# A change to a kernel

A Trainium2 kernel in Tile. Each change is traced through the code before it is run; then its result is given, and at the end why.

## The inputs

From the reference program:

~~~python
kernel_name = 'mk_decoder_postln_d1_seqx_r2_0a5fe8'
~~~

The reference program's inputs, by name, type and shape:

~~~text
x: float32 [16, 256, 512]
ctx_1024: float32 [16, 256, 512]
L0_attn_norm_w: float32 [512]
L0_attn_in_proj_w: float32 [2320, 512]
L0_attn_conv_w: float32 [1280, 4]
L0_attn_conv_b: float32 [1280]
L0_attn_dt_bias: float32 [16]
L0_attn_A_log: float32 [16]
L0_attn_D: float32 [16]
L0_attn_ssm_norm_w: float32 [1024]
L0_attn_out_proj_w: float32 [512, 1024]
L0_attn_post_norm_w: float32 [512]
L0_attn_gate_w: float32 [1376, 512]
L0_attn_up_w: float32 [1376, 512]
L0_attn_down_w: float32 [512, 1376]
L0_xattn_Wq: float32 [512, 512]
L0_xattn_bq: float32 [512]
L0_xattn_Wk: float32 [512, 512]
L0_xattn_bk: float32 [512]
L0_xattn_Wv: float32 [512, 512]
L0_xattn_bv: float32 [512]
L0_xattn_Wo: float32 [512, 512]
L0_xattn_bo: float32 [512]
L0_ffn_w1: float32 [2048, 512]
L0_ffn_b1: float32 [2048]
L0_ffn_w2: float32 [512, 2048]
L0_ffn_b2: float32 [512]
~~~

## The kernel

This version passes the check below. Parts that the changes do not touch are left out, as marked.

~~~python
from contextlib import ExitStack
import concourse.bass as bass
import concourse.tile as tile
from concourse import mybir
from concourse.masks import make_identity
from concourse._compat import with_exitstack
F32 = mybir.dt.float32
F16 = mybir.dt.float16
F8 = mybir.dt.float8e4
AF = mybir.ActivationFunctionType
ALU = mybir.AluOpType
AX = mybir.AxisListType
PSUM = bass.MemoryType.PSUM
DRAM = bass.MemoryType.DRAM
D = 512
DI = 1024
NH = 16
E_IN = 2320
INTER = 1376
FT = (INTER + 127) // 128
HF = 2048
WS = 64.0
INV = 1.0 / WS
GRID = 24576.0
A_MIN = -120.0
@with_exitstack
def decoder(ctx: ExitStack, tc: tile.TileContext, T, out, nb=16, dbg=None, parts="ABC"):
    nc = tc.nc
    act = nc.scalar.activation
    vec = nc.vector
    pool = nc.gpsimd
    mm = nc.tensor.matmul
    NT = nb * 256
    const = ctx.enter_context(tc.tile_pool(name="const", bufs=1))
    dram = ctx.enter_context(tc.tile_pool(name="dram", bufs=1, space=DRAM))
    rows = ctx.enter_context(tc.tile_pool(name="drows", bufs=4, space=DRAM))
    ident = const.tile([128, 128], F32, name="ident")
    make_identity(nc, ident)
    tri = const.tile([128, 256], F32, name="tri")
# ... lines 40 to 42 left out
    ones = const.tile([128, 128], F32, name="ones")
    pool.memset(ones, 1.0)
    mhalf = const.tile([128, 4], F32, name="mhalf")
    pool.memset(mhalf, -0.5)
    def bcast(ap, p):
        return bass.AP(tensor=ap.tensor, offset=ap.offset, ap=[[0, p]] + [list(d) for d in ap.ap])
    def vecload(name, cols):
        t = const.tile([128, cols], F32, name=f"v_{name}")
        nc.sync.dma_start(out=t, in_=T[name])
        return t
    def scaled(src, cols, name):
        t = const.tile([128, cols], F32, name=name)
        vec.tensor_scalar(t, src, WS, None, ALU.mult)
        return t
    def split_w(hi, lo, src, k, c0, c1, stage, scale):
        n = min(128, src.shape[0] - k * 128)
        st = stage.tile([128, 1024], F32, name="wst")
        w = c1 - c0
        nc.sync.dma_start(out=st[:n, :w], in_=src[k * 128:k * 128 + n, c0:c1])
        sc = scale if isinstance(scale, float) else scale[:n, k:k + 1]
        act(hi[:n, k, c0:c1], st[:n, :w], AF.Copy, scale=sc)
        vec.scalar_tensor_tensor(lo[:n, k, c0:c1], st[:n, :w], sc, hi[:n, k, c0:c1],
                                 ALU.mult, ALU.subtract)
    def rsqrt(dst, src, n, mul, eps):
        pool.tensor_scalar(dst, src, mul, eps, ALU.mult, ALU.add)
        pool.tensor_tensor(dst, dst, mhalf[:, :n], ALU.pow)
    def mm3(ps, ah, al, bh, bl, first, last):
        mm(ps, ah, bh, start=first, stop=False)
        mm(ps, ah, bl, start=False, stop=False)
        mm(ps, al, bh, start=False, stop=last)
    h1d = dram.tile([NT, D], F32, name="h1d")
    u2d = dram.tile([2, NT, D], F16, name="u2d")
    x1d = dram.tile([NT, D], F32, name="x1d")
    if "A" in parts:
        with ExitStack() as es:
            wp = es.enter_context(tc.tile_pool(name="wA", bufs=1))
            stg = es.enter_context(tc.tile_pool(name="stA", bufs=2))
            wk = es.enter_context(tc.tile_pool(name="wkA", bufs=2))
            sm = es.enter_context(tc.tile_pool(name="smA", bufs=2))
            ps = es.enter_context(tc.tile_pool(name="psA", bufs=2, space=PSUM))
# ... lines 83 to 87 left out
            cws = const.tile([128, 10, 4], F32, name="cws")
# ... lines 89 to 91 left out
            dtb = const.tile([128, 2, NH], F32, name="dtb")
            aexp = const.tile([128, 2, NH], F32, name="aexp")
# ... lines 94 to 96 left out
            aneg = const.tile([128, 2, NH], F32, name="aneg")
# ... lines 98 to 100 left out
            amod = const.tile([128, 2, NH], F32, name="amod")
            vec.tensor_scalar(amod, aneg, -1e30, None, ALU.max)
            gmask = const.tile([128, 384], F32, name="gmask")
            vec.tensor_copy(gmask[:, 0:256], tri)
            vec.tensor_copy(gmask[:, 256:384], tri[:, 0:128])
            wih = wp.tile([128, 4, E_IN], F16, name="wih")
            wil = wp.tile([128, 4, E_IN], F16, name="wil")
            for c0, c1 in ((1024, 2048), (2048, 2320), (0, 1024)):
                for k in range(4):
                    split_w(wih, wil, T["in_proj_wT"], k, c0, c1, stg, nws)
            woh = wp.tile([128, 8, D], F16, name="woh")
            wol = wp.tile([128, 8, D], F16, name="wol")
            for k in range(8):
                split_w(woh, wol, T["out_proj_wT"], k, 0, D, stg, sws)
            for b in range(nb):
                tok = slice(b * 256, b * 256 + 256)
                xb = wk.tile([128, 2, D], F32, name="xb")
                nc.sync.dma_start(out=xb, in_=T["x"][tok].rearrange("(j p) d -> p j d", p=128))
                ss = sm.tile([128, 2], F32, name="ss")
                junk = wk.tile([128, D], F32, name="junk", bufs=1)
                for j in range(2):
                    act(junk, xb[:, j], AF.Square, accum_out=ss[:, j:j + 1])
                r = sm.tile([128, 2], F32, name="r")
                rsqrt(r, ss, 2, 1.0 / D, 1e-6)
                ut = wk.tile([128, 2, 2, D], F16, name="ut", bufs=1)
                uT = wk.tile([128, 2, 4, 256], F16, name="uT")
# ... lines 127 to 133 left out
                uh, ul = uT[:, 0], uT[:, 1]
                pdt = ps.tile([128, 2, NH], F32, name="pdt", tag="sm", bufs=1)
# ... lines 136 to 140 left out
                v = sm.tile([128, 2, NH], F32, name="v")
                vec.scalar_tensor_tensor(v, pdt, INV, dtb, ALU.mult, ALU.add)
                ev = sm.tile([128, 2, NH], F32, name="ev")
                act(ev, v, AF.Abs)
                act(ev, ev, AF.Exp, scale=-1.0)
                uu = sm.tile([128, 2, NH], F32, name="uu")
                vec.tensor_scalar(uu, ev, 1.0, None, ALU.add)
                ln = sm.tile([128, 2, NH], F32, name="ln")
                act(ln, uu, AF.Ln)
                dm = sm.tile([128, 2, NH], F32, name="dm")
                vec.tensor_scalar(dm, uu, -1.0, 1e-30, ALU.add, ALU.max)
                rc = sm.tile([128, 2, NH], F32, name="rc")
# ... lines 153 to 157 left out
                dt = sm.tile([128, 2, NH], F32, name="dt")
                vec.scalar_tensor_tensor(dt, v, 0.0, ln, ALU.max, ALU.add)
                aa = sm.tile([128, 2, 2, NH], F32, name="aa")
                at = sm.tile([128, 2, NH], F32, name="at")
                vec.scalar_tensor_tensor(at, dt, 1.0, aneg, ALU.min, ALU.mult)
                am = sm.tile([128, 2, NH], F32, name="am")
# ... lines 164 to 166 left out
                ag = sm.tile([128, 2, NH], F32, name="ag")
                vec.tensor_scalar(ag, at, GRID, None, ALU.add)
                vec.tensor_scalar(aa[:, :, 0], ag, GRID, None, ALU.subtract)
                vec.tensor_tensor(aa[:, :, 1], at, aa[:, :, 0], ALU.subtract)
                pcs = ps.tile([128, 2, 2 * NH], F32, name="pcs", tag="sm", bufs=1)
                aaf = aa.rearrange("p j s h -> p j (s h)")
                mm(pcs[:, 0], tri[:, 0:128], aaf[:, 0], start=True, stop=True)
                mm(pcs[:, 1], tri[:, 0:128], aaf[:, 1], start=True, stop=False)
                mm(pcs[:, 1], ones, aaf[:, 0], start=False, stop=True)
                nhi = sm.tile([128, 2, NH], F32, name="nhi")
                vec.tensor_scalar(nhi, pcs[:, :, 0:NH], -1.0, None, ALU.mult)
                wsc = sm.tile([128, 2, NH], F32, name="wsc")
                act(wsc, pcs[:, :, NH:2 * NH], AF.Exp, scale=-1.0)
                vec.tensor_tensor(wsc, wsc, dt, ALU.mult)
                prw = ps.tile([2 * NH, 256], F32, name="prw", tag="sm", bufs=1)
                mm(prw, aaf[:, 0], tri, start=True, stop=False)
                mm(prw[:, 128:256], aaf[:, 1], tri[:, 0:128], start=False, stop=True)
                rw = sm.tile([2 * NH, 2, 256], F32, name="rw", bufs=1)
                vec.tensor_copy(rw[:, 0], prw)
                act(rw[:, 1], prw, AF.Exp)
                rd = rows.tile([2 * NH, 256], F32, name="rd")
                nc.sync.dma_start(out=rd[0:NH], in_=rw[0:NH, 0])
                nc.sync.dma_start(out=rd[NH:2 * NH], in_=rw[NH:2 * NH, 1])
                hiBs = []
                for hh in range(4):
                    hiB = wk.tile([128, 4, 256], F32, name="hiB", bufs=5)
                    nc.sync.dma_start(out=hiB, in_=bcast(rd[hh * 4:hh * 4 + 4], 128))
                    hiBs.append(hiB)
                elB = wk.tile([128, 8, 256], F32, name="elB", bufs=1)
                rde = rd[NH:2 * NH].rearrange("(i e) t -> e i t", e=2)
                for e in range(2):
                    nc.sync.dma_start(out=elB[e * 64:e * 64 + 64], in_=bcast(rde[e], 64))
                xcs = []
                bc = wk.tile([128, 2, 256], F32, name="bc")
                for mp in (8, 4, 5, 6, 7):
                    pm = ps.tile([128, 2, 256], F32, name="pm", tag="mm", bufs=3)
                    for q in range(2):
                        m = mp * 2 + q
                        for k in range(4):
                            mm3(pm[:, q], wih[:, k, m * 128:m * 128 + 128],
                                wil[:, k, m * 128:m * 128 + 128], uh[:, k], ul[:, k],
                                k == 0, k == 3)
                    acc = wk.tile([128, 2, 256], F32, name="acc")
                    for q in range(2):
                        c = mp * 2 + q - 8
                        act(acc[:, q], pm[:, q], AF.Identity, scale=cws[:, c, 3:4], bias=cb[:, c:c + 1])
                        for s in range(1, 4):
                            vec.scalar_tensor_tensor(acc[:, q, s:], pm[:, q, :256 - s],
                                                     cws[:, c, 3 - s:4 - s], acc[:, q, s:],
                                                     ALU.mult, ALU.add)
                    if mp == 8:
                        dst = bc
                    else:
                        dst = wk.tile([128, 2, 256], F32, name="xc", bufs=5)
                        xcs.append(dst)
                    act(dst, acc, AF.Silu)
                szs = []
                for mp in range(4):
                    pm = ps.tile([128, 2, 256], F32, name="pm", tag="mm", bufs=3)
                    for q in range(2):
                        m = mp * 2 + q
                        for k in range(4):
                            mm3(pm[:, q], wih[:, k, m * 128:m * 128 + 128],
                                wil[:, k, m * 128:m * 128 + 128], uh[:, k], ul[:, k],
                                k == 0, k == 3)
                    sz = wk.tile([128, 2, 256], F32, name="sz", bufs=6)
                    act(sz, pm, AF.Silu, scale=INV)
                    szs.append(sz)
                pg = ps.tile([128, 384], F32, name="pg", tag="t", bufs=2)
                mm(pg[:, 0:256], bc[:, 0, 0:128], bc[:, 1], start=True, stop=True)
                mm(pg[:, 256:384], bc[:, 0, 128:256], bc[:, 1, 128:256], start=True, stop=True)
                gm = wk.tile([128, 384], F32, name="gm", bufs=1)
                vec.tensor_tensor(gm, pg, gmask, ALU.mult)
                xss = []
                for gq in range(2):
                    xs = wk.tile([128, 2, 512], F32, name="xs", bufs=2)
                    xss.append(xs)
                    for j in range(2):
                        pt = ps.tile([128, 4, 128], F32, name="pt", tag="t", bufs=2)
                        for q in range(4):
                            nc.tensor.transpose(pt[:, q], xcs[gq * 2 + q // 2][:, q % 2, j * 128:j * 128 + 128], ident)
                        w = wsc[:, j, gq * 8:gq * 8 + 8].unsqueeze(2).broadcast_to([128, 8, 64])
                        vec.tensor_tensor(
                            xs[:, j].rearrange("p (h d) -> p h d", d=64),
                            pt.rearrange("p a (h d) -> p (a h) d", d=64), w, ALU.mult)
                gTs = []
                sq = wk.tile([128, 2, 256], F32, name="sq", bufs=1)
                for i2 in range(4):
                    py = ps.tile([128, 2, 256], F32, name="py", tag="y", bufs=2)
                    hiB = hiBs[i2]
                    for q in range(2):
                        ee = wk.tile([128, 2, 384], F32, name="ee", bufs=4)
                        for e in range(2):
                            h = i2 * 4 + q * 2 + e
                            for j in range(2):
                                tj = slice(j * 128, j * 128 + 128)
                                pool.tensor_scalar(ee[:, e, j * 256:j * 256 + 128], hiB[:, q * 2 + e, tj],
                                                   nhi[:, j, h:h + 1], 0.0, ALU.add, ALU.min)
                            act(ee[:, e, 128:256], hiB[:, q * 2 + e, 128:256], AF.Exp,
                                bias=nhi[:, 0, h:h + 1])
                        ed = ee.rearrange("p e (j t) -> p e j t", t=128)[:, :, 0:3:2]
                        act(ed, ed, AF.Exp)
                        vec.tensor_tensor(ee, ee, gm.unsqueeze(1).broadcast_to([128, 2, 384]), ALU.mult)
                        for e in range(2):
                            h = i2 * 4 + q * 2 + e
                            pp = slice(e * 64, e * 64 + 64)
                            hc = slice((h % 8) * 64, (h % 8) * 64 + 64)
                            mm(py[pp, q], xss[h // 8][:, 0, hc], ee[:, e, 0:256], start=True, stop=False)
                            mm(py[pp, q, 128:256], xss[h // 8][:, 1, hc], ee[:, e, 256:384],
                               start=False, stop=True)
                    t1 = wk.tile([128, 2, 256], F32, name="t1")
                    vec.tensor_tensor(t1, py, elB[:, i2 * 2:i2 * 2 + 2], ALU.mult)
                    for q in range(2):
                        i = i2 * 2 + q
                        vec.scalar_tensor_tensor(t1[:, q], xcs[i2][:, q], dsk[:, i:i + 1], t1[:, q],
                                                 ALU.mult, ALU.add)
                    g = wk.tile([128, 2, 256], F32, name="g")
                    vec.scalar_tensor_tensor(g.rearrange("p a t -> p (a t)"),
                                             t1.rearrange("p a t -> p (a t)"), WS,
                                             szs[i2].rearrange("p a t -> p (a t)"),
                                             ALU.mult, ALU.mult)
                    gT = wk.tile([128, 2, 2, 256], F16, name="gT", bufs=6)
                    gTs.append(gT)
                    gh = gT[:, 0]
                    act(gh, g, AF.Copy)
                    vec.tensor_tensor(gT[:, 1], g, gh, ALU.subtract)
                    if i2 == 0:
                        pool.tensor_tensor(sq, g, g, ALU.mult)
                    else:
                        g2 = wk.tile([128, 2, 256], F32, name="g2", bufs=1)
                        pool.tensor_tensor(g2, g, g, ALU.mult)
                        pool.tensor_tensor(sq, sq, g2, ALU.add)
                pss = ps.tile([128, 2], F32, name="pss", tag="sm", bufs=1)
# ... lines 300 to 303 left out
                ssg = sm.tile([128, 2], F32, name="ssg")
                vec.tensor_copy(ssg, pss)
                rg = sm.tile([128, 2], F32, name="rg")
                rsqrt(rg, ssg, 2, 1.0 / (DI * WS * WS), 1e-6)
                pool.tensor_scalar(rg, rg, INV * INV, None, ALU.mult)
                h1 = wk.tile([128, 2, D], F32, name="h1", bufs=1)
                ss2 = sm.tile([128, 2], F32, name="ss2")
                for j in range(2):
                    tj = slice(j * 128, j * 128 + 128)
                    po = ps.tile([128, D], F32, name="po", tag="mm", bufs=3)
                    for k in range(8):
                        mm3(po, gTs[k // 2][:, 0, k % 2, tj], gTs[k // 2][:, 1, k % 2, tj], woh[:, k], wol[:, k], k == 0, k == 7)
                    vec.scalar_tensor_tensor(h1[:, j], po, rg[:, j:j + 1], xb[:, j], ALU.mult, ALU.add)
                    act(junk, h1[:, j], AF.Square, accum_out=ss2[:, j:j + 1])
                nc.sync.dma_start(out=h1d[tok].rearrange("(j p) d -> p j d", p=128), in_=h1)
                r2 = sm.tile([128, 2], F32, name="r2")
                rsqrt(r2, ss2, 2, 1.0 / D, 1e-6)
                u2 = wk.tile([128, 2, 2, D], F16, name="u2", bufs=1)
# ... lines 322 to 327 left out
                if dbg is not None:
                    nc.sync.dma_start(out=dbg["h1"][tok].rearrange("(j p) d -> p j d", p=128), in_=h1)
    NB2 = max(1, nb // 2)
    def layer_norm(sm, dst, src):
        st = sm.tile([128, 6], F32, name="bnst")
        vec.bn_stats(st, src)
        mv = sm.tile([128, 2], F32, name="bnmv")
        vec.bn_aggr(mv, st)
        rs = sm.tile([128, 2], F32, name="lnrs")
        rsqrt(rs[:, 0:1], mv[:, 1:2], 1, 1.0, 1e-5)
        vec.scalar_tensor_tensor(rs[:, 1:2], mv[:, 0:1], -1.0, rs[:, 0:1], ALU.mult, ALU.mult)
        act(dst, src, AF.Identity, scale=rs[:, 0:1], bias=rs[:, 1:2])
    if "M" in parts:
        with ExitStack() as es:
            wp = es.enter_context(tc.tile_pool(name="wM", bufs=1))
            stg = es.enter_context(tc.tile_pool(name="stM", bufs=2))
            wk = es.enter_context(tc.tile_pool(name="wkM", bufs=2))
            sm = es.enter_context(tc.tile_pool(name="smM", bufs=4))
            ps = es.enter_context(tc.tile_pool(name="psM", bufs=2, space=PSUM))
            pw = vecload("post_norm_w", 4)
            pws = scaled(pw, 4, "pws")
            wgh = wp.tile([128, 4, INTER], F16, name="wgh")
            wgl = wp.tile([128, 4, INTER], F16, name="wgl")
            wuh = wp.tile([128, 4, INTER], F16, name="wuh")
            wul = wp.tile([128, 4, INTER], F16, name="wul")
            for c0, c1 in ((0, 688), (688, INTER)):
# ... lines 354 to 356 left out
            wdh = wp.tile([128, FT, D], F16, name="wdh")
            wdl = wp.tile([128, FT, D], F16, name="wdl")
            for k in range(FT):
                split_w(wdh, wdl, T["down_wT"], k, 0, D, stg, WS)
            for b in range(NB2):
                tok = slice(b * 512, b * 512 + 512)
                uT = wk.tile([128, 2, 4, 512], F16, name="uTm")
                for i in range(2):
                    nc.sync.dma_start(out=uT[:, i], in_=u2d[i, tok], transpose=True)
                xb = wk.tile([128, 4, D], F32, name="xbm")
                hb = wk.tile([128, 4, D], F32, name="hbm")
# ... lines 368 to 371 left out
                hT = wk.tile([128, 2, FT, 512], F16, name="hT")
                for m in range(FT):
                    n = min(128, INTER - m * 128)
                    mc = slice(m * 128, m * 128 + n)
                    pgt = ps.tile([128, 512], F32, name="pgt", tag="g", bufs=3)
                    pup = ps.tile([128, 512], F32, name="pup", tag="u", bufs=3)
# ... lines 378 to 380 left out
                    sg = wk.tile([128, 512], F32, name="sg")
                    act(sg[:n], pgt[:n], AF.Silu, scale=INV)
                    hh = wk.tile([128, 512], F32, name="hh")
# ... lines 384 to 386 left out
                for j in range(4):
                    tj = slice(j * 128, j * 128 + 128)
                    pd = ps.tile([128, D], F32, name="pd", tag="d", bufs=2)
# ... lines 390 to 397 left out
    if "C" in parts:
        src1 = T["x1in"] if "x1in" in T else x1d
        with ExitStack() as es:
            wp = es.enter_context(tc.tile_pool(name="wC", bufs=1))
            stg = es.enter_context(tc.tile_pool(name="stC", bufs=2))
            wk = es.enter_context(tc.tile_pool(name="wkC", bufs=1))
            sm = es.enter_context(tc.tile_pool(name="smC", bufs=4))
            ps = es.enter_context(tc.tile_pool(name="psC", bufs=1, space=PSUM))
            qd = es.enter_context(tc.tile_pool(name="qd", bufs=2, space=DRAM))
            SC = float(1.0 / (32.0 ** 0.5))
            W = {}
            for nme in ("Wk", "Wv", "Wq", "Wo"):
                hi = wp.tile([128, 4, D], F16, name=nme + "h")
                lo = wp.tile([128, 4, D], F16, name=nme + "l")
# ... lines 412 to 414 left out
            w1h = wp.tile([128, 4, HF], F16, name="w1h")
            w1l = wp.tile([128, 4, HF], F16, name="w1l")
            for c0 in (0, 1024):
                for k in range(4):
                    split_w(w1h, w1l, T["w1T"], k, c0, c0 + 1024, stg, WS)
            w2q = wp.tile([128, 16, D], F8, name="w2q")
            for k in range(16):
                st = stg.tile([128, 1024], F32, name="wst")
# ... lines 423 to 428 left out
            bvb = wp.tile([128, D], F32, name="bvb")
            nc.sync.dma_start(out=bvb, in_=bcast(T["bv"], 128))
            bob = wp.tile([128, D], F32, name="bob")
            nc.sync.dma_start(out=bob, in_=bcast(T["bo"], 128))
            b2b = wp.tile([128, D], F32, name="b2b")
            nc.sync.dma_start(out=b2b, in_=bcast(T["b2"], 128))
            b2q = wp.tile([128, D], F16, name="b2q")
            vec.tensor_copy(b2q, b2b, saturate=False)
            NST = 2
            qst = [wp.tile([98, NH, 256], F16, name=f"qst{i}") for i in range(NST)]
            kst = [wp.tile([98, NH, 256], F16, name=f"kst{i}") for i in range(NST)]
            for i in range(NST):
                pool.memset(kst[i][96:98], 1.0)
            def split_T(src, hi_lo, xT, j):
                vec.tensor_copy(hi_lo[:, 0], src)
                pool.tensor_tensor(hi_lo[:, 1], src, hi_lo[:, 0], ALU.subtract)
                for i in range(2):
                    nc.sync.dma_start(out=xT[:, i, :, j * 128:j * 128 + 128], in_=hi_lo[:, i], transpose=True)
            for b in range(NB2):
                tok = slice(b * 512, b * 512 + 512)
                x1 = wk.tile([128, 4, D], F32, name="x1", bufs=1)
                nc.sync.dma_start(out=x1, in_=src1[tok].rearrange("(j p) d -> p j d", p=128))
                cT = wk.tile([128, 2, 4, 512], F16, name="cT")
                for k in range(4):
                    cf = wk.tile([128, 512], F32, name="cf", bufs=2)
# ... lines 454 to 456 left out
                xT = wk.tile([128, 2, 4, 512], F16, name="xT", tag="xT")
                for j in range(4):
                    hl = wk.tile([128, 2, D], F16, name="hl", bufs=2)
                    split_T(x1[:, j], hl, xT, j)
                kd = qd.tile([2, D, 512], F16, name="kd")
                qqd = qd.tile([2, D, 512], F16, name="qqd")
                for nme, aT, bia, sc, dd in (("Wk", cT, bks, INV, kd), ("Wq", xT, bqs, SC * INV, qqd)):
                    wh, wl = W[nme]
                    for m in range(4):
                        pp = ps.tile([128, 512], F32, name="pp", tag="mm", bufs=2)
# ... lines 467 to 469 left out
                        qf = wk.tile([128, 512], F32, name="qf", bufs=2)
                        vec.tensor_scalar(qf, pp, sc, bia[:, m:m + 1], ALU.mult, ALU.add)
                        qh = wk.tile([128, 2, 512], F16, name="qh", bufs=2)
# ... lines 473 to 475 left out
                vv = wk.tile([128, 4, D], F32, name="vv")
                for j in range(4):
                    tj = slice(j * 128, j * 128 + 128)
                    pp = ps.tile([128, 512], F32, name="pp", tag="mm", bufs=2)
# ... lines 480 to 482 left out
                aT = wk.tile([128, 2, 4, 512], F16, name="aT")
                for s in range(2):
# ... lines 485 to 491 left out
                    mx = sm.tile([128, 2, NH], F32, name="mx", bufs=2)
                    nm = sm.tile([128, 2, NH], F32, name="nm", bufs=2)
                    su = sm.tile([128, 2, NH], F32, name="su", bufs=2)
                    pnm = ps.tile([NH, 256], F32, name="pnm", tag="av", bufs=2)
                    for j in range(2):
                        tj = slice(j * 128, j * 128 + 128)
                        for h4 in range(4):
                            sc4 = ps.tile([128, 4, 256], F32, name="sc4", tag="sc", bufs=2)
# ... lines 500 to 504 left out
                            for h in range(4):
                                hh = h4 * 4 + h
                                jk = wk.tile([128, 256], F16, name="jk", bufs=2)
# ... lines 508 to 512 left out
                    nr = sm.tile([NH, 2, 256], F16, name="nr", bufs=2)
                    act(nr[:, 0], pnm, AF.Copy)
                    vec.tensor_tensor(nr[:, 1], pnm, nr[:, 0], ALU.subtract)
                    nrd = rows.tile([2, NH, 256], F16, name="nrd")
                    nc.sync.dma_start(out=nrd.rearrange("i h t -> h i t"), in_=nr)
                    nc.sync.dma_start(out=qs[96:98], in_=nrd)
                    for h4 in range(4):
                        pa = ps.tile([128, 256], F32, name="pa", tag="av", bufs=2)
                        for j in range(2):
                            tj = slice(j * 128, j * 128 + 128)
                            st4 = ps.tile([128, 4, 256], F32, name="st4", tag="sc", bufs=2)
                            for h in range(4):
                                mm(st4[:, h], ks[:, h4 * 4 + h, tj], qs[:, h4 * 4 + h], start=True, stop=True)
                            pT = wk.tile([128, 4, 256], F32, name="pT", bufs=3)
# ... lines 527 to 532 left out
                xT2 = wk.tile([128, 2, 4, 512], F16, name="xT2", tag="xT")
                for j in range(4):
                    tj = slice(j * 128, j * 128 + 128)
                    pool.tensor_tensor(x1[:, j], x1[:, j], bob, ALU.add)
                    pp = ps.tile([128, 512], F32, name="pp", tag="mm", bufs=2)
# ... lines 538 to 541 left out
                    hl = wk.tile([128, 2, D], F16, name="hl", bufs=2)
# ... lines 543 to 545 left out
                hq = wk.tile([128, 16, 512], F8, name="hq")
                for m in range(16):
                    pp = ps.tile([128, 512], F32, name="pp", tag="mm", bufs=2)
# ... lines 549 to 552 left out
                for j in range(4):
                    tj = slice(j * 128, j * 128 + 128)
                    pp = ps.tile([128, 512], F32, name="pp", tag="mm", bufs=2)
                    for k in range(16):
                        mm(pp, hq[:, k, tj], w2q[:, k], start=(k == 0), stop=(k == 15))
                    oq = wk.tile([128, D], F16, name="oq", bufs=2)
# ... lines 559 to 566 left out
    def col(a, n):
        return f(a.reshape(n, 128).T)
# ... lines 569 to 596 left out
def kernel(**inputs):
# ... lines 598 to 602 left out
    T = {}
    for name, a in arrays.items():
        T[name] = nc.dram_tensor(name, a.shape, mybir.dt.from_np(a.dtype), kind="ExternalInput").ap()
    out = nc.dram_tensor("out", (4096, D), F32, kind="ExternalOutput").ap()
    with tile.TileContext(nc) as tc:
        decoder(tc, T, out, parts="AMC")
# ... lines 609 to 611 left out
~~~

## The check

Each version is built for the chip and then run in the instruction-level simulator with its race detector on. The run must end, and the outputs must be finite and agree with the reference within bounds. A version can fail by a data race, a semaphore race, a deadlock, NaN or inf, wrong values, a read of memory that it has not written, or a refusal by the build. The simulator fills memory that was never written with NaN and refuses most reads of bytes that still belong to an earlier tile. Tile gives a tile its slot at its first write; tiles of one tag take their slots in the order in which the code first writes them, while other ready work may be reordered; a deadlock over slots is found when the kernel is built.

## Change 1, to the kernel above

~~~diff
--- before.py
+++ after.py
@@ -1,4 +1,4 @@
-from contextlib import ExitStack
+from contextlib import ExitStack, nullcontext
 import concourse.bass as bass
 import concourse.tile as tile
 from concourse import mybir
@@ -56,7 +56,7 @@
         return t
     def split_w(hi, lo, src, k, c0, c1, stage, scale):
         n = min(128, src.shape[0] - k * 128)
-        st = stage.tile([128, 1024], F32, name="wst")
+        st = stage.tile([128, 512], F32, name="wst")
         w = c1 - c0
         nc.sync.dma_start(out=st[:n, :w], in_=src[k * 128:k * 128 + n, c0:c1])
         sc = scale if isinstance(scale, float) else scale[:n, k:k + 1]
@@ -103,16 +103,24 @@
             gmask = const.tile([128, 384], F32, name="gmask")
             vec.tensor_copy(gmask[:, 0:256], tri)
             vec.tensor_copy(gmask[:, 256:384], tri[:, 0:128])
+            lnd = const.tile([128, 2], F32, name="lnd")
+            pool.memset(lnd, 1.0)
+            dsk64 = scaled(dsk, 8, "dsk64")
             wih = wp.tile([128, 4, E_IN], F16, name="wih")
             wil = wp.tile([128, 4, E_IN], F16, name="wil")
-            for c0, c1 in ((1024, 2048), (2048, 2320), (0, 1024)):
-                for k in range(4):
-                    split_w(wih, wil, T["in_proj_wT"], k, c0, c1, stg, nws)
             woh = wp.tile([128, 8, D], F16, name="woh")
             wol = wp.tile([128, 8, D], F16, name="wol")
-            for k in range(8):
-                split_w(woh, wol, T["out_proj_wT"], k, 0, D, stg, sws)
-            for b in range(nb):
+            def weights_in():
+                for c0, c1 in ((2048, 2320), (1024, 1536), (0, 512), (1536, 2048), (512, 1024)):
+                    for k in range(4):
+                        split_w(wih, wil, T["in_proj_wT"], k, c0, c1, stg, nws)
+                for k in range(8):
+                    split_w(woh, wol, T["out_proj_wT"], k, 0, D, stg, sws)
+            S = [dict() for _ in range(nb)]
+            last = {"silu": None, "exp": None}
+            def after(key):
+                return tc.issue_after(last[key].ins) if last[key] is not None else nullcontext()
+            def norm(b):
                 tok = slice(b * 256, b * 256 + 256)
                 xb = wk.tile([128, 2, D], F32, name="xb")
                 nc.sync.dma_start(out=xb, in_=T["x"][tok].rearrange("(j p) d -> p j d", p=128))
@@ -123,7 +131,7 @@
                 r = sm.tile([128, 2], F32, name="r")
                 rsqrt(r, ss, 2, 1.0 / D, 1e-6)
                 ut = wk.tile([128, 2, 2, D], F16, name="ut", bufs=1)
-                uT = wk.tile([128, 2, 4, 256], F16, name="uT")
+                uT = wk.tile([128, 2, 4, 256], F16, name="uT", bufs=3)
                 for j in range(2):
                     act(ut[:, 0, j], xb[:, j], AF.Copy, scale=r[:, j:j + 1])
                     vec.scalar_tensor_tensor(ut[:, 1, j], xb[:, j], r[:, j:j + 1], ut[:, 0, j],
@@ -131,7 +139,9 @@
                     for i in range(2):
                         nc.sync.dma_start(out=uT[:, i, :, j * 128:j * 128 + 128], in_=ut[:, i, j],
                                           transpose=True)
-                uh, ul = uT[:, 0], uT[:, 1]
+                S[b]["u"] = (uT[:, 0], uT[:, 1])
+            def steps1(b):
+                uh, ul = S[b]["u"]
                 pdt = ps.tile([128, 2, NH], F32, name="pdt", tag="sm", bufs=1)
                 for j in range(2):
                     tj = slice(j * 128, j * 128 + 128)
@@ -142,11 +152,13 @@
                 vec.scalar_tensor_tensor(v, pdt, INV, dtb, ALU.mult, ALU.add)
                 ev = sm.tile([128, 2, NH], F32, name="ev")
                 act(ev, v, AF.Abs)
-                act(ev, ev, AF.Exp, scale=-1.0)
+                ln = sm.tile([128, 2, NH], F32, name="ln")
                 uu = sm.tile([128, 2, NH], F32, name="uu")
-                vec.tensor_scalar(uu, ev, 1.0, None, ALU.add)
-                ln = sm.tile([128, 2, NH], F32, name="ln")
-                act(ln, uu, AF.Ln)
+                with after("silu"):
+                    act(lnd[:, 1:2], lnd[:, 0:1], AF.Ln)
+                    act(ev, ev, AF.Exp, scale=-1.0)
+                    vec.tensor_scalar(uu, ev, 1.0, None, ALU.add)
+                    act(ln, uu, AF.Ln)
                 dm = sm.tile([128, 2, NH], F32, name="dm")
                 vec.tensor_scalar(dm, uu, -1.0, 1e-30, ALU.add, ALU.max)
                 rc = sm.tile([128, 2, NH], F32, name="rc")
@@ -157,7 +169,7 @@
                 vec.tensor_tensor(ln, ln, dm, ALU.add)
                 dt = sm.tile([128, 2, NH], F32, name="dt")
                 vec.scalar_tensor_tensor(dt, v, 0.0, ln, ALU.max, ALU.add)
-                aa = sm.tile([128, 2, 2, NH], F32, name="aa")
+                aa = sm.tile([128, 2, 2 * NH], F32, name="aa")
                 at = sm.tile([128, 2, NH], F32, name="at")
                 vec.scalar_tensor_tensor(at, dt, 1.0, aneg, ALU.min, ALU.mult)
                 am = sm.tile([128, 2, NH], F32, name="am")
@@ -166,136 +178,153 @@
                 vec.tensor_scalar(at, at, A_MIN, None, ALU.max)
                 ag = sm.tile([128, 2, NH], F32, name="ag")
                 vec.tensor_scalar(ag, at, GRID, None, ALU.add)
-                vec.tensor_scalar(aa[:, :, 0], ag, GRID, None, ALU.subtract)
-                vec.tensor_tensor(aa[:, :, 1], at, aa[:, :, 0], ALU.subtract)
+                vec.tensor_scalar(aa[:, :, 0:NH], ag, GRID, None, ALU.subtract)
+                vec.tensor_tensor(aa[:, :, NH:2 * NH], at, aa[:, :, 0:NH], ALU.subtract)
+                S[b]["aa"], S[b]["dt"] = aa, dt
+            def steps2(b):
+                aa, dt = S[b]["aa"], S[b]["dt"]
                 pcs = ps.tile([128, 2, 2 * NH], F32, name="pcs", tag="sm", bufs=1)
-                aaf = aa.rearrange("p j s h -> p j (s h)")
-                mm(pcs[:, 0], tri[:, 0:128], aaf[:, 0], start=True, stop=True)
-                mm(pcs[:, 1], tri[:, 0:128], aaf[:, 1], start=True, stop=False)
-                mm(pcs[:, 1], ones, aaf[:, 0], start=False, stop=True)
+                mm(pcs[:, 0], tri[:, 0:128], aa[:, 0], start=True, stop=True)
+                mm(pcs[:, 1], tri[:, 0:128], aa[:, 1], start=True, stop=False)
+                mm(pcs[:, 1], ones, aa[:, 0], start=False, stop=True)
                 nhi = sm.tile([128, 2, NH], F32, name="nhi")
                 vec.tensor_scalar(nhi, pcs[:, :, 0:NH], -1.0, None, ALU.mult)
                 wsc = sm.tile([128, 2, NH], F32, name="wsc")
-                act(wsc, pcs[:, :, NH:2 * NH], AF.Exp, scale=-1.0)
-                vec.tensor_tensor(wsc, wsc, dt, ALU.mult)
+                with after("silu"):
+                    act(wsc, pcs[:, :, NH:2 * NH], AF.Exp, scale=-1.0)
+                vec.scalar_tensor_tensor(wsc, wsc, WS, dt, ALU.mult, ALU.mult)
                 prw = ps.tile([2 * NH, 256], F32, name="prw", tag="sm", bufs=1)
-                mm(prw, aaf[:, 0], tri, start=True, stop=False)
-                mm(prw[:, 128:256], aaf[:, 1], tri[:, 0:128], start=False, stop=True)
+                mm(prw, aa[:, 0], tri, start=True, stop=False)
+                mm(prw[:, 128:256], aa[:, 1], tri[:, 0:128], start=False, stop=True)
                 rw = sm.tile([2 * NH, 2, 256], F32, name="rw", bufs=1)
                 vec.tensor_copy(rw[:, 0], prw)
-                act(rw[:, 1], prw, AF.Exp)
+                with after("silu"):
+                    last["exp"] = act(rw[:, 1], prw, AF.Exp)
                 rd = rows.tile([2 * NH, 256], F32, name="rd")
                 nc.sync.dma_start(out=rd[0:NH], in_=rw[0:NH, 0])
                 nc.sync.dma_start(out=rd[NH:2 * NH], in_=rw[NH:2 * NH, 1])
-                hiBs = []
-                for hh in range(4):
-                    hiB = wk.tile([128, 4, 256], F32, name="hiB", bufs=5)
-                    nc.sync.dma_start(out=hiB, in_=bcast(rd[hh * 4:hh * 4 + 4], 128))
-                    hiBs.append(hiB)
-                elB = wk.tile([128, 8, 256], F32, name="elB", bufs=1)
-                rde = rd[NH:2 * NH].rearrange("(i e) t -> e i t", e=2)
+                S[b]["rd"], S[b]["nhi"], S[b]["wsc"] = rd, nhi, wsc
+                S[b]["hiB"], S[b]["elB"] = [], []
+                for g in range(4):
+                    hiB = wk.tile([128, 4, 256], F32, name="hiB", bufs=4)
+                    nc.sync.dma_start(out=hiB, in_=bcast(rd[g * 4:g * 4 + 4], 128))
+                    S[b]["hiB"].append(hiB)
+            def decay(b):
+                nhi = S[b]["nhi"]
+                S[b]["ee"] = []
+                for g in range(4):
+                    hiB = S[b]["hiB"][g]
+                    for q in range(2):
+                        ee = wk.tile([128, 2, 384], F32, name="ee", bufs=8)
+                        for e in range(2):
+                            h = g * 4 + q * 2 + e
+                            for j in range(2):
+                                tj = slice(j * 128, j * 128 + 128)
+                                vec.tensor_scalar(ee[:, e, j * 256:j * 256 + 128], hiB[:, q * 2 + e, tj],
+                                                  nhi[:, j, h:h + 1], 0.0, ALU.add, ALU.min)
+                            with after("silu"):
+                                act(ee[:, e, 128:256], hiB[:, q * 2 + e, 128:256], AF.Exp,
+                                    bias=nhi[:, 0, h:h + 1])
+                        ed = ee.rearrange("p e (j t) -> p e j t", t=128)[:, :, 0:3:2]
+                        with after("silu"):
+                            last["exp"] = act(ed, ed, AF.Exp)
+                        S[b]["ee"].append(ee)
+            def project(b, mp):
+                uh, ul = S[b]["u"]
+                pm = ps.tile([128, 2, 256], F32, name="pm", tag="mm", bufs=4)
+                for q in range(2):
+                    m = mp * 2 + q
+                    for k in range(4):
+                        mm3(pm[:, q], wih[:, k, m * 128:m * 128 + 128],
+                            wil[:, k, m * 128:m * 128 + 128], uh[:, k], ul[:, k], k == 0, k == 3)
+                return pm
+            def conv(b, mp, dst):
+                pm = project(b, mp)
+                acc = wk.tile([128, 2, 256], F32, name="acc", bufs=3)
+                for q in range(2):
+                    c = mp * 2 + q - 8
+                    act(acc[:, q], pm[:, q], AF.Identity, scale=cws[:, c, 3:4], bias=cb[:, c:c + 1])
+                    for s in range(1, 4):
+                        vec.scalar_tensor_tensor(acc[:, q, s:], pm[:, q, :256 - s],
+                                                 cws[:, c, 3 - s:4 - s], acc[:, q, s:],
+                                                 ALU.mult, ALU.add)
+                with after("exp"):
+                    last["silu"] = act(dst, acc, AF.Silu)
+            def mixing(b):
+                bc = wk.tile([128, 2, 256], F32, name="bc")
+                conv(b, 8, bc)
+                pg = ps.tile([128, 384], F32, name="pg", tag="t", bufs=1)
+                mm(pg[:, 0:256], bc[:, 0, 0:128], bc[:, 1], start=True, stop=True)
+                mm(pg[:, 256:384], bc[:, 0, 128:256], bc[:, 1, 128:256], start=True, stop=True)
+                gm = wk.tile([128, 384], F32, name="gm")
+                vec.tensor_tensor(gm, pg, gmask, ALU.mult)
+                S[b]["gm"] = gm
+            def group_in(b, g):
+                xc = wk.tile([128, 2, 256], F32, name="xc", bufs=3)
+                conv(b, 4 + g, xc)
+                pm = project(b, g)
+                sz = wk.tile([128, 2, 256], F32, name="sz", bufs=2)
+                with after("exp"):
+                    last["silu"] = act(sz, pm, AF.Silu, scale=INV)
+                elB = wk.tile([128, 2, 256], F32, name="elB", bufs=2)
+                rde = S[b]["rd"][NH + g * 4:NH + g * 4 + 4].rearrange("(i e) t -> e i t", e=2)
                 for e in range(2):
                     nc.sync.dma_start(out=elB[e * 64:e * 64 + 64], in_=bcast(rde[e], 64))
-                xcs = []
-                bc = wk.tile([128, 2, 256], F32, name="bc")
-                for mp in (8, 4, 5, 6, 7):
-                    pm = ps.tile([128, 2, 256], F32, name="pm", tag="mm", bufs=3)
+                esz = wk.tile([128, 2, 256], F32, name="esz", bufs=2)
+                pool.tensor_tensor(esz, sz, elB, ALU.mult)
+                xdz = wk.tile([128, 2, 256], F32, name="xdz", bufs=2)
+                pool.tensor_tensor(xdz, sz, xc, ALU.mult)
+                S[b][g] = (xc, esz, xdz)
+            def group_out(b, g):
+                xc, esz, xdz = S[b][g]
+                wsc, gm = S[b]["wsc"], S[b]["gm"]
+                pt = ps.tile([128, 2, 2, 128], F32, name="pt", tag="t", bufs=1)
+                for j in range(2):
                     for q in range(2):
-                        m = mp * 2 + q
-                        for k in range(4):
-                            mm3(pm[:, q], wih[:, k, m * 128:m * 128 + 128],
-                                wil[:, k, m * 128:m * 128 + 128], uh[:, k], ul[:, k],
-                                k == 0, k == 3)
-                    acc = wk.tile([128, 2, 256], F32, name="acc")
-                    for q in range(2):
-                        c = mp * 2 + q - 8
-                        act(acc[:, q], pm[:, q], AF.Identity, scale=cws[:, c, 3:4], bias=cb[:, c:c + 1])
-                        for s in range(1, 4):
-                            vec.scalar_tensor_tensor(acc[:, q, s:], pm[:, q, :256 - s],
-                                                     cws[:, c, 3 - s:4 - s], acc[:, q, s:],
-                                                     ALU.mult, ALU.add)
-                    if mp == 8:
-                        dst = bc
-                    else:
-                        dst = wk.tile([128, 2, 256], F32, name="xc", bufs=5)
-                        xcs.append(dst)
-                    act(dst, acc, AF.Silu)
-                szs = []
-                for mp in range(4):
-                    pm = ps.tile([128, 2, 256], F32, name="pm", tag="mm", bufs=3)
-                    for q in range(2):
-                        m = mp * 2 + q
-                        for k in range(4):
-                            mm3(pm[:, q], wih[:, k, m * 128:m * 128 + 128],
-                                wil[:, k, m * 128:m * 128 + 128], uh[:, k], ul[:, k],
-                                k == 0, k == 3)
-                    sz = wk.tile([128, 2, 256], F32, name="sz", bufs=6)
-                    act(sz, pm, AF.Silu, scale=INV)
-                    szs.append(sz)
-                pg = ps.tile([128, 384], F32, name="pg", tag="t", bufs=2)
-                mm(pg[:, 0:256], bc[:, 0, 0:128], bc[:, 1], start=True, stop=True)
-                mm(pg[:, 256:384], bc[:, 0, 128:256], bc[:, 1, 128:256], start=True, stop=True)
-                gm = wk.tile([128, 384], F32, name="gm", bufs=1)
-                vec.tensor_tensor(gm, pg, gmask, ALU.mult)
-                xss = []
-                for gq in range(2):
-                    xs = wk.tile([128, 2, 512], F32, name="xs", bufs=2)
-                    xss.append(xs)
+                        nc.tensor.transpose(pt[:, j, q], xc[:, q, j * 128:j * 128 + 128], ident)
+                xs = wk.tile([128, 2, 4, 64], F32, name="xs")
+                w = wsc[:, :, g * 4:g * 4 + 4].unsqueeze(3).broadcast_to([128, 2, 4, 64])
+                vec.tensor_tensor(xs, pt.rearrange("p j q (e d) -> p j (q e) d", d=64), w, ALU.mult)
+                py = ps.tile([128, 2, 256], F32, name="py", tag="y", bufs=2)
+                for q in range(2):
+                    ee = S[b]["ee"][g * 2 + q]
+                    vec.tensor_tensor(ee, ee, gm.unsqueeze(1).broadcast_to([128, 2, 384]), ALU.mult)
+                    for e in range(2):
+                        pp = slice(e * 64, e * 64 + 64)
+                        mm(py[pp, q], xs[:, 0, q * 2 + e], ee[:, e, 0:256], start=True, stop=False)
+                        mm(py[pp, q, 128:256], xs[:, 1, q * 2 + e], ee[:, e, 256:384], start=False, stop=True)
+                tt = wk.tile([128, 2, 256], F32, name="tt")
+                vec.tensor_tensor(tt, py, esz, ALU.mult)
+                for q in range(2):
+                    i = g * 2 + q
+                    vec.scalar_tensor_tensor(tt[:, q], xdz[:, q], dsk64[:, i:i + 1], tt[:, q],
+                                             ALU.mult, ALU.add)
+                gT = wk.tile([128, 2, 2, 256], F16, name="gT", bufs=5)
+                act(gT[:, 0], tt, AF.Copy)
+                pool.tensor_tensor(gT[:, 1], tt, gT[:, 0], ALU.subtract)
+                if g == 0:
+                    sq = wk.tile([128, 2, 256], F32, name="sq")
+                    S[b]["sq"], S[b]["gT"] = sq, []
+                    pool.tensor_tensor(sq, tt, tt, ALU.mult)
+                else:
+                    sq = S[b]["sq"]
+                    g2 = wk.tile([128, 2, 256], F32, name="g2", bufs=1)
+                    pool.tensor_tensor(g2, tt, tt, ALU.mult)
+                    pool.tensor_tensor(sq, sq, g2, ALU.add)
+                S[b]["gT"].append(gT)
+            def finish(b):
+                tok = slice(b * 256, b * 256 + 256)
+                sq, gTs = S[b]["sq"], S[b]["gT"]
+                pos = []
+                for j in range(2):
+                    po = ps.tile([128, D], F32, name="po", tag="mm", bufs=4)
+                    pos.append(po)
+                for k0, k1 in ((0, 6), (6, 8)):
                     for j in range(2):
-                        pt = ps.tile([128, 4, 128], F32, name="pt", tag="t", bufs=2)
-                        for q in range(4):
-                            nc.tensor.transpose(pt[:, q], xcs[gq * 2 + q // 2][:, q % 2, j * 128:j * 128 + 128], ident)
-                        w = wsc[:, j, gq * 8:gq * 8 + 8].unsqueeze(2).broadcast_to([128, 8, 64])
-                        vec.tensor_tensor(
-                            xs[:, j].rearrange("p (h d) -> p h d", d=64),
-                            pt.rearrange("p a (h d) -> p (a h) d", d=64), w, ALU.mult)
-                gTs = []
-                sq = wk.tile([128, 2, 256], F32, name="sq", bufs=1)
-                for i2 in range(4):
-                    py = ps.tile([128, 2, 256], F32, name="py", tag="y", bufs=2)
-                    hiB = hiBs[i2]
-                    for q in range(2):
-                        ee = wk.tile([128, 2, 384], F32, name="ee", bufs=4)
-                        for e in range(2):
-                            h = i2 * 4 + q * 2 + e
-                            for j in range(2):
-                                tj = slice(j * 128, j * 128 + 128)
-                                pool.tensor_scalar(ee[:, e, j * 256:j * 256 + 128], hiB[:, q * 2 + e, tj],
-                                                   nhi[:, j, h:h + 1], 0.0, ALU.add, ALU.min)
-                            act(ee[:, e, 128:256], hiB[:, q * 2 + e, 128:256], AF.Exp,
-                                bias=nhi[:, 0, h:h + 1])
-                        ed = ee.rearrange("p e (j t) -> p e j t", t=128)[:, :, 0:3:2]
-                        act(ed, ed, AF.Exp)
-                        vec.tensor_tensor(ee, ee, gm.unsqueeze(1).broadcast_to([128, 2, 384]), ALU.mult)
-                        for e in range(2):
-                            h = i2 * 4 + q * 2 + e
-                            pp = slice(e * 64, e * 64 + 64)
-                            hc = slice((h % 8) * 64, (h % 8) * 64 + 64)
-                            mm(py[pp, q], xss[h // 8][:, 0, hc], ee[:, e, 0:256], start=True, stop=False)
-                            mm(py[pp, q, 128:256], xss[h // 8][:, 1, hc], ee[:, e, 256:384],
-                               start=False, stop=True)
-                    t1 = wk.tile([128, 2, 256], F32, name="t1")
-                    vec.tensor_tensor(t1, py, elB[:, i2 * 2:i2 * 2 + 2], ALU.mult)
-                    for q in range(2):
-                        i = i2 * 2 + q
-                        vec.scalar_tensor_tensor(t1[:, q], xcs[i2][:, q], dsk[:, i:i + 1], t1[:, q],
-                                                 ALU.mult, ALU.add)
-                    g = wk.tile([128, 2, 256], F32, name="g")
-                    vec.scalar_tensor_tensor(g.rearrange("p a t -> p (a t)"),
-                                             t1.rearrange("p a t -> p (a t)"), WS,
-                                             szs[i2].rearrange("p a t -> p (a t)"),
-                                             ALU.mult, ALU.mult)
-                    gT = wk.tile([128, 2, 2, 256], F16, name="gT", bufs=6)
-                    gTs.append(gT)
-                    gh = gT[:, 0]
-                    act(gh, g, AF.Copy)
-                    vec.tensor_tensor(gT[:, 1], g, gh, ALU.subtract)
-                    if i2 == 0:
-                        pool.tensor_tensor(sq, g, g, ALU.mult)
-                    else:
-                        g2 = wk.tile([128, 2, 256], F32, name="g2", bufs=1)
-                        pool.tensor_tensor(g2, g, g, ALU.mult)
-                        pool.tensor_tensor(sq, sq, g2, ALU.add)
+                        tj = slice(j * 128, j * 128 + 128)
+                        for k in range(k0, k1):
+                            mm3(pos[j], gTs[k // 2][:, 0, k % 2, tj], gTs[k // 2][:, 1, k % 2, tj],
+                                woh[:, k], wol[:, k], k == 0, k == 7)
                 pss = ps.tile([128, 2], F32, name="pss", tag="sm", bufs=1)
                 for j in range(2):
                     for q in range(2):
@@ -306,14 +335,13 @@
                 rg = sm.tile([128, 2], F32, name="rg")
                 rsqrt(rg, ssg, 2, 1.0 / (DI * WS * WS), 1e-6)
                 pool.tensor_scalar(rg, rg, INV * INV, None, ALU.mult)
+                xr = wk.tile([128, 2, D], F32, name="xr", bufs=1)
+                nc.sync.dma_start(out=xr, in_=T["x"][tok].rearrange("(j p) d -> p j d", p=128))
                 h1 = wk.tile([128, 2, D], F32, name="h1", bufs=1)
                 ss2 = sm.tile([128, 2], F32, name="ss2")
-                for j in range(2):
-                    tj = slice(j * 128, j * 128 + 128)
-                    po = ps.tile([128, D], F32, name="po", tag="mm", bufs=3)
-                    for k in range(8):
-                        mm3(po, gTs[k // 2][:, 0, k % 2, tj], gTs[k // 2][:, 1, k % 2, tj], woh[:, k], wol[:, k], k == 0, k == 7)
-                    vec.scalar_tensor_tensor(h1[:, j], po, rg[:, j:j + 1], xb[:, j], ALU.mult, ALU.add)
+                junk = wk.tile([128, D], F32, name="junk2", bufs=1)
+                for j in range(2):
+                    vec.scalar_tensor_tensor(h1[:, j], pos[j], rg[:, j:j + 1], xr[:, j], ALU.mult, ALU.add)
                     act(junk, h1[:, j], AF.Square, accum_out=ss2[:, j:j + 1])
                 nc.sync.dma_start(out=h1d[tok].rearrange("(j p) d -> p j d", p=128), in_=h1)
                 r2 = sm.tile([128, 2], F32, name="r2")
@@ -325,8 +353,30 @@
                                              ALU.mult, ALU.subtract)
                 for i in range(2):
                     nc.sync.dma_start(out=u2d[i, tok].rearrange("(j p) d -> p j d", p=128), in_=u2[:, i])
-                if dbg is not None:
+                if dbg is not None and "h1" in dbg:
                     nc.sync.dma_start(out=dbg["h1"][tok].rearrange("(j p) d -> p j d", p=128), in_=h1)
+            norm(0)
+            if nb > 1:
+                norm(1)
+            weights_in()
+            steps1(0)
+            steps2(0)
+            for b in range(nb):
+                if b + 2 < nb:
+                    norm(b + 2)
+                if b + 1 < nb:
+                    steps1(b + 1)
+                decay(b)
+                if b + 1 < nb:
+                    steps2(b + 1)
+                mixing(b)
+                for g in range(4):
+                    group_in(b, g)
+                    if g > 0:
+                        group_out(b, g - 1)
+                group_out(b, 3)
+                finish(b)
+                S[b] = None
     NB2 = max(1, nb // 2)
     def layer_norm(sm, dst, src):
         st = sm.tile([128, 6], F32, name="bnst")
@@ -350,7 +400,7 @@
             wgl = wp.tile([128, 4, INTER], F16, name="wgl")
             wuh = wp.tile([128, 4, INTER], F16, name="wuh")
             wul = wp.tile([128, 4, INTER], F16, name="wul")
-            for c0, c1 in ((0, 688), (688, INTER)):
+            for c0, c1 in ((0, 512), (512, 1024), (1024, INTER)):
                 for k in range(4):
                     split_w(wgh, wgl, T["gate_wT"], k, c0, c1, stg, pws)
                     split_w(wuh, wul, T["up_wT"], k, c0, c1, stg, pws)
@@ -414,12 +464,12 @@
                 W[nme] = (hi, lo)
             w1h = wp.tile([128, 4, HF], F16, name="w1h")
             w1l = wp.tile([128, 4, HF], F16, name="w1l")
-            for c0 in (0, 1024):
+            for c0 in range(0, HF, 512):
                 for k in range(4):
-                    split_w(w1h, w1l, T["w1T"], k, c0, c0 + 1024, stg, WS)
+                    split_w(w1h, w1l, T["w1T"], k, c0, c0 + 512, stg, WS)
             w2q = wp.tile([128, 16, D], F8, name="w2q")
             for k in range(16):
-                st = stg.tile([128, 1024], F32, name="wst")
+                st = stg.tile([128, 512], F32, name="wst")
                 nc.sync.dma_start(out=st[:, :D], in_=T["w2T"][k * 128:k * 128 + 128])
                 vec.tensor_copy(w2q[:, k], st[:, :D], saturate=False)
             bqs = vecload("bq", 4)
~~~

### Trace

1. The diff in order:
   - The `nullcontext` import is added.
   - `wst` shrinks from 1024 to 512 columns. Its users in_proj, gate/up and w1 are rechunked.
   - `lnd` and `dsk64` are added.
   - Block A becomes functions over `S[b]`, with `last`/`after` edges on ScalarE.
   - `uT` gets 3 slots, and `aa` is flat as [128,2,32].
   - `wsc` gains a factor WS. `hiB` has 4 slots and `ee` has 8, filled by VectorE.
   - PSUM tag `mm` goes 3→4 and `t` goes 2→1. `elB`, `xs`, `xc`, `sz` and `pt` become per group.
   - `esz`, `xdz`, `tt`, `xr` and `junk2` are new, and the two `po` tiles are interleaved.
   - A driver loop runs norm two blocks ahead and steps one block ahead.

2. Do the weight pieces fit and cover?
   - In_proj widths are 272, 512, 512, 512, 512. They cover 0..2320 once.
   - Gate/up widths are 512, 512, 352, ending at 1376. w1 uses four pieces of 512 over 2048.
   - out_proj and down use D=512, and `st[:, :D]` is exactly 512.
   - The calls for the C projections are left out; their destinations are D wide.
   - `weights_in()` runs before `steps1(0)`, the first reader. All pieces are in range.

3. Is every name written before it is read?
   - `lnd` is memset to 1.0 in both columns, then column 0 is read and column 1 is written by `AF.Ln`.
   - `dsk64` reads `dsk`, whose load is left out. The old code indexes `dsk[:, i:i + 1]` for i up to 7, which agrees with 8 columns.
   - `norm(0)` sets `S[0]["u"]`. `steps1(0)` sets `aa` and `dt`. `steps2(0)` sets `rd`, `nhi`, `wsc` and `hiB`. `decay(0)` sets `ee`. `mixing(0)` sets `gm`.
   - At b=15 both guards are false; its state came from norm at b=13 and steps at b=14.
   - `S[b] = None` comes after `finish(b)`, and no later call takes that b.

4. Does the lookahead outrun the slots?
   - `uT`: at b=0, norm(2) takes slot 2 while blocks 0 and 1 hold 0 and 1. At b=1, norm(3) needs block 0's slot, whose last reader is group_in(0,3), traced earlier.
   - `xb`: two slots. norm(2) reuses block 0's, last read in norm(0), because `finish` now loads `xr` instead.
   - `nhi` and `wsc`: two slots. steps2(b+1) writes beside block b, and b-1 is finished.
   - `hiB`: four slots. steps2(b+1) writes them after decay(b), their last reader.
   - `ee`: eight slots. decay(b+1) follows group_out(b,3), which consumed the last of block b's.
   - `rd`: a DRAM tile of the pool `rows`, opened with `bufs=4`, with two live blocks.
   - Every reuse has its last reader earlier in the trace.

5. Same question inside a block.
   - group_in(b,g) precedes group_out(b,g-1), so g and g-1 are live. `xc` has 3 slots; `esz`, `xdz`, `sz` and `elB` have 2. At g=2, group 0 was consumed in the g=1 trip.
   - `gT` has 5. Block 1's g=0 takes the fifth, and g=1 reuses block 0's first, read by the earlier finish(0).
   - `acc` is consumed within `conv`.
   - `gm` and `sq` have two each, for one live block.

6. Could the one-slot PSUM tags wait in a circle?
   - `sm` order is pdt(b+1), pcs(b+1), prw(b+1), pss(b). Each is evacuated before the next is written in the code.
   - `t` order is pg, pt0..pt3. pg is read by the `gm` multiply and pt by the `xs` multiply.
   - `mm` has 4. `finish` holds two `po` tiles, written first in order 0, 1, and every earlier pm has a reader already traced.
   - Banks: 1+4+1+2=8. `pt` and `po` are 2048 bytes each, and pg is 1536. PSUM is exactly full and legal.

7. Can the `issue_after` edges oppose data edges?
   - In steps1(1), `last["silu"]` is still None. In steps1(2) it is block 0's last Silu.
   - The Silu of mixing(0) follows the `rw` Exp of steps2(1), which needs u(1), prw and the sm slot; none waits for mixing(0).
   - At b=15 the Silus follow the last decay Exp.
   - The VectorE instruction inside the block gets no edge, since edges concern the engine of the given instruction. All edges point backward, so no circle forms.

8. Are the accumulation groups intact?
   - `finish` runs k=0..5 for j=0, then j=1, then k=6,7 for each. Both groups are open at once, but in separate full banks. The Trainium skill's PSUM page limits a start's clearing to one bank in the quadrants written, so neither clears the other.
   - `py`: q=0 completes on a 64-partition half before q=1 starts there; e=0 and e=1 use separate quadrants.
   - The transposes in `pt` do not accumulate.
   - pcs[:,1] starts after pcs[:,0] has closed, and cleared bits leave its data.

9. Head indices and scale.
   - `pt[:, j, q]` is the transpose of chunk i=2g+q. Merging q and e gives four heads, matching `wsc[:, :, g * 4:g * 4 + 4]`. At g=3, q=1, e=1 that is head 15.
   - `xs[:, 0, q * 2 + e]` is [128,64]. The `ee` index g*2+q matches decay's append order.
   - `elB` takes rd rows 16+4g..+3; e picks the partition half and i the chunk. At g=3 these are rows 28..31.
   - Old: (py·el + dsk·xc)·64·sz. New: (64py)·(sz·el) + (sz·xc)·(64dsk). These are equal, so the rg constant still fits.

10. Operand legality.
    - GpSimd now handles esz, xdz, gT low parts and squares, all SBUF.
    - VectorE reads PSUM in one tensor only for `tt`, `xs` and `h1`; their other tensors are SBUF.
    - `xs` uses three free dims with a zero-stride w.
    - GpSimd reads of ScalarE or DMA output are tracked through tile accesses.

11. SBUF space for block A, bytes per partition.
    - Weights: 37120+16384=53504. Staging: 4096.
    - wk: xb 8192, junk 2048, ut 4096, uT 12288, hiB 16384, ee 24576, acc 6144, bc 4096, gm 3072, xc 6144. That is 87040.
    - sz, elB, esz, xdz, xs, tt and sq at 4096 each make 28672; gT 10240; g2 2048; xr 4096; h1 4096; junk2 2048; u2 4096. wk is 142336.
    - The printed `sm` tiles come to about 6016, const about 5100 with small unseen tiles.
    - Total near 211050 against about 208 KiB.
    - The old wk sums to 136704 with 8192 staging, so growth is 5632-4096, plus 64 for the two const tiles: 1600. It fits with under 2 KiB left, the const figure being partly estimated.

12. The riskiest access is the early reuse by steps2(b+1) of `hiB` and the shared `sm` bank; `decay(b)` being traced before `steps2(b + 1)` closes the first, and the prior evacuations close the second. The tight space sum is the remaining doubt, with an unseen constant or padding able to turn it into a refusal. No certain fault was met, so the forecast is a pass.

Verdict before the run: it passes the check (chance of passing: 84 in 100).

### Result

The version passed the check.

## Why change 1 passed

A near version produced NaN or inf:

~~~text
NonfiniteError: dt.float32@lnd_123_set:[[1, 128], [1, 1]]_acted has 128 nan elements, 100%
~~~

From that version to this one:

~~~diff
--- before.py
+++ after.py
@@ -104,5 +104,5 @@
             vec.tensor_copy(gmask[:, 0:256], tri)
             vec.tensor_copy(gmask[:, 256:384], tri[:, 0:128])
-            lnd = const.tile([128, 1], F32, name="lnd")
+            lnd = const.tile([128, 2], F32, name="lnd")
             pool.memset(lnd, 1.0)
             dsk64 = scaled(dsk, 8, "dsk64")
@@ -156,5 +156,5 @@
                 uu = sm.tile([128, 2, NH], F32, name="uu")
                 with after("silu"):
-                    act(lnd, lnd, AF.Ln)
+                    act(lnd[:, 1:2], lnd[:, 0:1], AF.Ln)
                     act(ev, ev, AF.Exp, scale=-1.0)
                     vec.tensor_scalar(uu, ev, 1.0, None, ALU.add)
~~~

The easiest place to break is the `lnd` activation, which serves no printed reader and runs in every `steps1`, once per block for 16 blocks. `pool.memset(lnd, 1.0)` runs once, outside that function. The line `act(lnd[:, 1:2], lnd[:, 0:1], AF.Ln)` reads column 0 and writes column 1, so column 0 stays 1.0 and each run gives ln 1 = 0.

The near version had a [128, 1] tile and `act(lnd, lnd, AF.Ln)`, feeding each result into the next call. By arithmetic the first call gives 0, and the next takes the log of 0, which is not finite. The message names `lnd` with `128 nan elements, 100%`, one per partition. Which call raised it is not printed. The deciding rule is arithmetic on the code's in-place update, and the message shows that the checker stops on an activation's NaN result even in a tile that feeds no output.

The other risks close in the code: `decay(b)` precedes `steps2(b + 1)`, so the four `hiB` slots have had their last reader; PSUM tags take 1+4+1+2 = 8 banks; and the factor WS in `wsc` and `dsk64` replaces the old one. The simulator pass does not show a chip run; that is not run.

The trace in hindsight. The forecast was right. Step 3 decided the near case: it noted that column 0 is read and column 1 written, though it did not carry the activation over 16 calls or say that an in-place form would drift to NaN. Steps 4 to 9 closed the slot, bank, edge and scale risks. Step 11's sum recounts to 142336 for wk and 1600 of growth. Its const figure rested partly on left-out tiles, step 3 relied on the unseen load of `dsk`, and step 2 left the C projection calls unseen. The pass settles the space doubt for the build. Step 12 named `hiB` and the `sm` bank as riskiest and passed over `lnd`.

To carry over. When a change adds a dummy activation inside a repeated function, evaluate it over successive calls and check that its input is not its own output, since an activation whose result becomes NaN fails this check even if its tile is unused.
